# Rebalanced head-key expansion and a finer interleave of attention and feed-forward work across the Activation, Vector and Tensor queues

A Trainium2 kernel in raw Bass, reviewed for correctness before it was run.

## The reference

~~~python
import numpy as np
import jax
import jax.numpy as jnp
def _softmax(x, axis=-1):
    return jax.nn.softmax(x, axis=axis)
def _gelu(x):
    return jax.nn.gelu(x, approximate=True)
def _silu(x):
    return jax.nn.silu(x)
def _sigmoid(x):
    return jax.nn.sigmoid(x)
def _layernorm(x, axis=-1, eps=1e-05):
    m = jnp.mean(x, axis=axis, keepdims=True)
    v = jnp.var(x, axis=axis, keepdims=True)
    return (x - m) / jnp.sqrt(v + eps)
def _scatter_add(tgt, idx, src, axis=0):
    return tgt.at[idx].add(src)
def _segment_sum(src, seg, n):
    return jax.ops.segment_sum(src, seg, n)
kernel_name = 'mk_audio_tower_d1_tok_audfeat1024_r4_018d99'
def setup_inputs(seed: int=0):
    np.random.seed(seed)
    _w = jnp.asarray
    def _rec_inputs():
        import jax
        import jax.numpy as jnp
        _rk = jax.random.key(seed)
        x = -0.000125008 + 0.999885 * jax.random.normal(jax.random.fold_in(_rk, 1), (64, 125, 64), jnp.float32)
        return x
    x = _rec_inputs()
    def _L0_tok_setup():
        import jax, jax.numpy as jnp
        import numpy as np
        from jax import lax
        N_CHANNELS = 64
        FRONTEND_DIM = 256
        TEMPORAL_KERNEL = 32
        TEMPORAL_STRIDE = 4
        GAUSS_SIGMA = 2.0
        GAUSS_KSIZE = int(GAUSS_SIGMA * 4) + 1
        GAUSS_PAD = GAUSS_KSIZE // 2
        LN_EPS = 1e-05
        def _gaussian_kernel():
            t = jnp.arange(GAUSS_KSIZE, dtype=jnp.float32) - (GAUSS_KSIZE - 1) / 2
            g = jnp.exp(-t ** 2 / (2.0 * GAUSS_SIGMA ** 2))
            return g / g.sum()
        def _depthwise_conv1d(x_nct, w_c1k, stride, pad):
            return lax.conv_general_dilated(x_nct, w_c1k, window_strides=(stride,), padding=[(pad, pad)], dimension_numbers=('NCH', 'OIH', 'NCH'), feature_group_count=N_CHANNELS)
        key = jax.random.key(seed)
        k1, k2, k3, k4, k5, k6 = jax.random.split(key, 6)
        B, T, C, D = (16, 2048, N_CHANNELS, FRONTEND_DIM)
        x = jax.random.normal(k1, (B, T, C), dtype=jnp.float32)
        w_temporal = jax.random.normal(k2, (C, 1, TEMPORAL_KERNEL), dtype=jnp.float32) * (1.0 / TEMPORAL_KERNEL)
        w_proj = jax.random.normal(k3, (D, C), dtype=jnp.float32) * (1.0 / np.sqrt(C))
        b_proj = jax.random.normal(k4, (D,), dtype=jnp.float32) * 0.01
        ln_gamma = jnp.ones((D,), dtype=jnp.float32)
        ln_beta = jnp.zeros((D,), dtype=jnp.float32)
        return {'x': x, 'w_temporal': w_temporal, 'w_proj': w_proj, 'b_proj': b_proj, 'ln_gamma': ln_gamma, 'ln_beta': ln_beta}
    _L0_tok_all = _L0_tok_setup()
    _L0_tok_in = {k: v for k, v in _L0_tok_all.items() if k in ('w_temporal', 'w_proj', 'b_proj', 'ln_gamma', 'ln_beta')}
    del _L0_tok_all
    def _L0_attn_setup():
        import jax, jax.numpy as jnp
        import numpy as np
        key = jax.random.key(seed)
        k1, k2, k3 = jax.random.split(key, 3)
        B, S, D, N = (2, 512, 256, 16)
        H = D // N
        x = jax.random.normal(k1, (B, S, D), dtype=jnp.float32)
        W_qkv = jax.random.normal(k2, (N, D, 3 * H), dtype=jnp.float32) / np.sqrt(D).astype(np.float32)
        W_out = jax.random.normal(k3, (N, H, D), dtype=jnp.float32) / np.sqrt(D).astype(np.float32)
        return {'x': x, 'W_qkv': W_qkv, 'W_out': W_out}
    _L0_attn_all = _L0_attn_setup()
    _L0_attn_in = {k: v for k, v in _L0_attn_all.items() if k in ('W_qkv', 'W_out')}
    del _L0_attn_all
    def _L0_ffn_setup():
        import jax, jax.numpy as jnp
        import numpy as np
        B, N, D, E, R, K = (4, 512, 256, 8, 64, 2)
        key = jax.random.key(seed)
        ks = jax.random.split(key, 5)
        scale = 0.02
        return {'x': jax.random.normal(ks[0], (B, N, D), dtype=jnp.float32), 'gate_w': jax.random.normal(ks[1], (D, E), dtype=jnp.float32) * scale, 'Wu': jax.random.normal(ks[2], (E, D, R), dtype=jnp.float32) * scale, 'Wv': jax.random.normal(ks[3], (E, D, R), dtype=jnp.float32) * scale, 'Wo': jax.random.normal(ks[4], (E, R, D), dtype=jnp.float32) * scale}
    _L0_ffn_all = _L0_ffn_setup()
    _L0_ffn_in = {k: v for k, v in _L0_ffn_all.items() if k in ('gate_w', 'Wu', 'Wv', 'Wo')}
    del _L0_ffn_all
    return {'x': x, 'L0_tok_w_temporal': _L0_tok_in['w_temporal'], 'L0_tok_w_proj': _L0_tok_in['w_proj'], 'L0_tok_b_proj': _L0_tok_in['b_proj'], 'L0_tok_ln_gamma': _L0_tok_in['ln_gamma'], 'L0_tok_ln_beta': _L0_tok_in['ln_beta'], 'L0_attn_W_qkv': _L0_attn_in['W_qkv'], 'L0_attn_W_out': _L0_attn_in['W_out'], 'L0_ffn_gate_w': _L0_ffn_in['gate_w'], 'L0_ffn_Wu': _L0_ffn_in['Wu'], 'L0_ffn_Wv': _L0_ffn_in['Wv'], 'L0_ffn_Wo': _L0_ffn_in['Wo']}
def reference(x, L0_tok_w_temporal, L0_tok_w_proj, L0_tok_b_proj, L0_tok_ln_gamma, L0_tok_ln_beta, L0_attn_W_qkv, L0_attn_W_out, L0_ffn_gate_w, L0_ffn_Wu, L0_ffn_Wv, L0_ffn_Wo):
    import jax
    import jax.numpy as jnp
    def _L0_tok_ref(x, w_temporal, w_proj, b_proj, ln_gamma, ln_beta):
        import jax, jax.numpy as jnp
        import numpy as np
        from jax import lax
        N_CHANNELS = 64
        FRONTEND_DIM = 256
        TEMPORAL_KERNEL = 32
        TEMPORAL_STRIDE = 4
        GAUSS_SIGMA = 2.0
        GAUSS_KSIZE = int(GAUSS_SIGMA * 4) + 1
        GAUSS_PAD = GAUSS_KSIZE // 2
        LN_EPS = 1e-05
        def _gaussian_kernel():
            t = jnp.arange(GAUSS_KSIZE, dtype=jnp.float32) - (GAUSS_KSIZE - 1) / 2
            g = jnp.exp(-t ** 2 / (2.0 * GAUSS_SIGMA ** 2))
            return g / g.sum()
        def _depthwise_conv1d(x_nct, w_c1k, stride, pad):
            return lax.conv_general_dilated(x_nct, w_c1k, window_strides=(stride,), padding=[(pad, pad)], dimension_numbers=('NCH', 'OIH', 'NCH'), feature_group_count=N_CHANNELS)
        x_nct = jnp.transpose(x, (0, 2, 1))
        gk = jnp.broadcast_to(_gaussian_kernel()[None, None, :], (N_CHANNELS, 1, GAUSS_KSIZE))
        x_smooth = _depthwise_conv1d(x_nct, gk, stride=1, pad=GAUSS_PAD)
        x_strided = _depthwise_conv1d(x_smooth, w_temporal, stride=TEMPORAL_STRIDE, pad=0)
        x_strided = jnp.transpose(x_strided, (0, 2, 1))
        h = jnp.einsum('btc,dc->btd', x_strided, w_proj) + b_proj
        mu = jnp.mean(h, axis=-1, keepdims=True)
        xc = h - mu
        var = jnp.mean(xc * xc, axis=-1, keepdims=True)
        out = xc * lax.rsqrt(var + LN_EPS) * ln_gamma + ln_beta
        return out
    def _L0_attn_ref(x, W_qkv, W_out):
        import jax, jax.numpy as jnp
        import numpy as np
        B, S, D = x.shape
        head_dim = W_qkv.shape[-1] // 3
        qkv = jnp.einsum('bsd,ndh->bnsh', x, W_qkv)
        q, k, v = jnp.split(qkv, 3, axis=-1)
        scale = jnp.asarray(1.0 / np.sqrt(head_dim), dtype=x.dtype)
        attn = jnp.einsum('bnqh,bnkh->bnqk', q, k) * scale
        mask = jnp.asarray(-10000000000.0, dtype=x.dtype) * (1.0 - jnp.tril(jnp.ones((S, S), dtype=x.dtype)))
        attn = jax.nn.softmax(attn + mask, axis=-1)
        out = jnp.einsum('bnqk,bnkh->bnqh', attn, v)
        out = out.reshape(B, -1, S)
        return jnp.einsum('bds,nhd->bsd', out, W_out)
    def _L0_ffn_ref(x, gate_w, Wu, Wv, Wo):
        import jax, jax.numpy as jnp
        import numpy as np
        B, N, D, E, R, K = (4, 512, 256, 8, 64, 2)
        logits = jnp.einsum('bnd,de->bne', x, gate_w)
        topv, topi = jax.lax.top_k(logits, K)
        w = jax.nn.softmax(topv, axis=-1)
        u = jnp.einsum('bnd,edr->bner', x, Wu)
        v = jnp.einsum('bnd,edr->bner', x, Wv)
        s = jax.nn.silu(u) * v
        Y = jnp.einsum('bner,erd->bned', s, Wo)
        y_sel = jnp.take_along_axis(Y, topi[..., None], axis=2)
        out = jnp.einsum('bnkd,bnk->bnd', y_sel, w)
        return out
    h = _L0_tok_ref(x, L0_tok_w_temporal, L0_tok_w_proj, L0_tok_b_proj, L0_tok_ln_gamma, L0_tok_ln_beta)
    h = h + _L0_attn_ref(_layernorm(h, axis=-1), L0_attn_W_qkv, L0_attn_W_out)
    h = h + _L0_ffn_ref(_layernorm(h, axis=-1), L0_ffn_gate_w, L0_ffn_Wu, L0_ffn_Wv, L0_ffn_Wo)
    return h
_drawn_inputs = setup_inputs
def setup_inputs(seed=0):
    import zlib
    import numpy as np
    out = dict(_drawn_inputs(seed))
    spreads = {'L0_tok_ln_gamma': (1.0, 0.2), 'L0_tok_ln_beta': (0.0, 0.1)}
    factors = {'L0_ffn_gate_w': 8.0, 'L0_ffn_Wu': 8.0, 'L0_ffn_Wv': 8.0, 'L0_ffn_Wo': 8.0}
    for name, (base, spread) in spreads.items():
        noise = np.random.default_rng([zlib.crc32(name.encode()), seed]).standard_normal(out[name].shape)
        drawn = base * np.exp(spread * noise) if base else spread * noise
        out[name] = jnp.asarray(drawn.astype(out[name].dtype))
    for name, factor in factors.items():
        out[name] = (out[name] * factor).astype(out[name].dtype)
    return out
~~~

## The kernel before

This version passed the check below.

Parts that the change does not touch are left out, as marked.

~~~python
from contextlib import ExitStack
import concourse.bass as bass
from concourse import mybir
B, T, C = 64, 125, 64
S, D = 24, 256
NH, HD = 16, 16
E, R = 8, 64
TAPS, STRIDE, GPAD = 32, 4, 4
EPS = 1e-5
G = 4
BG = B // G
TOK = BG * S
NJ = TOK // 128
SG = S // NJ
Q4 = BG // 4
NF = E * R // 128
NP = 4 + NJ
T4 = 4
SPAN = STRIDE * T4 * (S // T4 - 1)
K_DVE, K_ACT = 4, 3
K_POOL = 8 - K_DVE - K_ACT
PAD = 8
F32 = mybir.dt.float32
BF16 = mybir.dt.bfloat16
U32 = mybir.dt.uint32
ALU = mybir.AluOpType
ACT = mybir.ActivationFunctionType
X = mybir.AxisListType.X
def build(nc, x_in, band_in, taps_in, wproj_in, gamma_in, beta_in, wqkv_in, wout_in, gate_in, wup_in, wdown_in,
          constf_in, constb_in, out, v_scratch, o_scratch):
    with ExitStack() as ctx:
        def sb(name, shape, dt=F32):
            return ctx.enter_context(nc.sbuf_tensor(name, shape, dt))
        def sem(name):
            return ctx.enter_context(nc.semaphore(name))
        bank = [ctx.enter_context(nc.psum_tensor(f"bank{i}", [128, 512], F32)) for i in range(8)]
        taps_rep = sb("taps_rep", [T4 * TAPS, C])
        x_sb = sb("x_sb", [T, C // 2, 2, B])
        band = sb("band", [T4 * TAPS, T + SPAN])
        taps = sb("taps", [T4 * TAPS, T4, C])
        wproj = sb("wproj", [C + 1, D])
        gamma = sb("gamma", [128, D])
        beta = sb("beta", [128, D])
        wqkv = sb("wqkv", [128, 2, 3 * D])
        wout = sb("wout", [128, 2, D])
        gate = sb("gate", [128, 2, E])
        wup = sb("wup", [128, 2, 2 * E * R])
        wdown = sb("wdown", [128, NF, D])
        constf = sb("constf", [128, 144])
        constb = sb("constb", [128, 128 + NH * S], BF16)
        ident = constf[:, 0:128]
        headsel = constf[:, 128:136]
        iota = constf[:, 136:144]
        identb = constb[:, 0:128]
        causal = constb[:, 128:128 + NH * S]
        ones = sb("ones", [128, 128])
        neghalf = sb("neghalf", [128, NJ])
        toep = sb("toep", [T, C, S])
# ... lines 59 to 99 left out
        ug = sb("ug", [128, 2, TOK])
        sT = sb("sT", [128, NF, TOK])
        out_sb = sb("out_sb", [128, NJ, D])
        ld_small = sem("ld_small")
# ... lines 104 to 138 left out
        N_ZERO = 3
# ... lines 140 to 145 left out
        YT_BANK = [0, 1, 2, 5]
        block = ctx.enter_context(nc.Block())
        @block.sync
        def _(sp):
# ... lines 150 to 158 left out
            sp.dma_start(gate[:, :, :], gate_in.rearrange("(c p) n -> p c n", p=128)).then_inc(ld_ffn, 16)
            def attend(g):
                sp.wait_ge(act_proj, NP * (g + 1))
                if g >= 1:
                    sp.wait_ge(v_loaded, 64 * g)
# ... lines 164 to 189 left out
            for i in range(G + 1):
                if i < G:
                    attend(i)
                if i >= 1:
                    store(i - 1)
            sp.wait_ge(out_stored, 16 * G)
        @block.gpsimd
        def _(pool):
# ... lines 198 to 202 left out
            def rsqrt(k, n):
# ... lines 204 to 206 left out
                pool.tensor_tensor(rstd[k][:, :], vareps[k][:, :], neghalf[:, :], ALU.pow).then_inc(pool_rstd[k], 1)
            def expand_keys(g, half):
                pool.wait_ge(act_proj, NP * g + half + 1)
                if g >= 1 and half == 0:
                    pool.wait_ge(pe_score, Q4 * g)
                for n in range(K_DVE + K_ACT, 8):
                    pool.tensor_scalar(kexp[:, half, n, :], kT[:, half, :], headsel[:, n:n + 1], None, ALU.mult
                                       ).then_inc(pool_kexp, 1)
            rsqrt(0, 0)
            rsqrt(1, 0)
            for i in range(G + 1):
                if i >= 1:
                    rsqrt(2, i - 1)
                if i < G:
                    expand_keys(i, 0)
                    expand_keys(i, 1)
                if i + 1 < G:
                    rsqrt(0, i + 1)
                    rsqrt(1, i + 1)
        @block.scalar
        def _(act):
            act.dma_start(constf[:, :], constf_in).then_inc(ld_const, 16)
            act.dma_start(constb[:, :], constb_in).then_inc(ld_const, 16)
            act.dma_start(wproj[:, :], wproj_in).then_inc(ld_front, 16)
            act.dma_start(gamma[:, :], gamma_in.partition_broadcast(128)).then_inc(ld_front, 16)
            act.dma_start(beta[:, :], beta_in.partition_broadcast(128)).then_inc(ld_front, 16)
            act.dma_start(wout[:, :, :], wout_in.rearrange("(c p) n -> p c n", p=128)).then_inc(ld_front, 32)
            act.dma_start(wqkv[:, :, :], wqkv_in.rearrange("(c p) n -> p c n", p=128)).then_inc(ld_qkv, 16)
            for k in (0, 2):
                act.wait_ge(pe_toep, k + 1)
                act.copy(toep[:, :, 8 * k:8 * k + 8], bank[k][0:T, :].rearrange("p (t c) -> p c t", t=8)
                         ).then_inc(act_toep, 1)
            for k in range(2):
                act.wait_ge(pe_conv, k + 1)
                act.copy(y_b[:, 16 * k:16 * k + 16, :], bank[3 + k][0:B, 0:16 * S].rearrange("p (c t) -> p c t", t=S)
                         ).then_inc(act_yb, 1)
            for k in range(0, 4, 2):
                act.wait_ge(pe_yT, k + 1)
                for m in range(2):
                    act.copy(*y_rows(k, m)).then_inc(act_yT, 1)
            def copy_wsum():
                act.wait_ge(pe_wsum, 1)
                act.copy(wsum[:, :], bank[5][:, 0:D]).then_inc(act_wsum, 1)
            NJ1 = NP - 3
            def project(g):
                for k in range(NP):
                    act.wait_ge(pe_proj, NP * g + k + 1)
                    p = bank[k % 2]
                    if k < 2:
                        if g >= 1 and k == 0:
                            act.wait_ge(pool_kexp, 2 * K_POOL * g)
                            act.wait_ge(dve_kexp, 2 * K_DVE * g)
                        ins = act.copy(kT[:, k, :], p[:, 0:TOK])
                    elif k < 4:
                        if g >= 1:
                            act.wait_ge(pe_score, Q4 * g)
                        ins = act.mul(qT[:, k - 2, 0:TOK], p[:, 0:TOK], HD ** -0.5)
                    else:
                        if g >= 1:
                            act.wait_ge(v_stored, 16 * g)
                        ins = act.copy(v_sb[:, k - 4, :], p[:, 0:D])
                    ins.then_inc(act_proj, 1)
                    if k >= 3:
                        act.wait_ge(ld_const, 32)
                        act.wait_ge(act_proj, NP * g + 2)
                        for m in range(2 * K_ACT * (k - 3) // NJ1, 2 * K_ACT * (k - 2) // NJ1):
                            half, n = m // K_ACT, K_DVE + m % K_ACT
                            act.activation(kexp[:, half, n, :], kT[:, half, :], ACT.Copy,
                                           scale=headsel[:, n:n + 1]).then_inc(act_kexp, 1)
            def front_zT(n):
                if n >= 1:
                    act.wait_ge(pe_proj, NP * n)
                for k in range(2):
                    act.wait_ge(pe_zT, 2 * n + k + 1)
                    act.copy(zT[:, k, 0:TOK].rearrange("p (b s j) -> p j s b", b=BG, j=NJ),
                             bank[4 + k][:, 0:TOK].rearrange("p (j s b) -> p j s b", j=NJ, s=SG)
                             ).then_inc(act_zT, 1)
            def feed_z2T(c):
                for k in range(2):
                    act.wait_ge(pe_z2T, 2 * c + k + 1)
                    if c >= 1:
                        act.wait_ge(pe_up, 8 * c)
                    act.copy(z2T[:, k, :], bank[4 + k][:, 0:TOK]).then_inc(act_z2T, 1)
            def feed_logit(c):
                act.wait_ge(pe_logit, c + 1)
                act.copy(logitT[:, :], bank[5][0:E, 0:TOK]).then_inc(act_logit, 1)
            def tanh(c, j):
                act.wait_ge(pe_up, 8 * c + 2 * j + 1)
                if j >= 2:
                    act.wait_ge(dve_up, 8 * c + 2 * j - 3)
                act.activation(th[:, j % 2, :], bank[0][:, 0:TOK], ACT.Tanh, scale=0.5).then_inc(act_tanh, 1)
            def exp_gap(c):
                act.wait_ge(dve_gap, c + 1)
                act.activation(egap[:, :], gap[:, :], ACT.Exp).then_inc(act_egap, 1)
            def expand_weights(c):
                act.wait_ge(dve_wt, c + 1)
                if c >= 1:
                    act.wait_ge(pe_wbc, NF * c)
                act.copy(wexp[:, :, :, :], wt[:, :, :].unsqueeze(3).to_broadcast([128, NJ, E, R])
                         ).then_inc(act_wexp, 1)
            def exp_scores(g, u):
                act.wait_ge(dve_sub, Q4 * g + u + 1)
                act.activation(probs[:, u, :], probs[:, u, :], ACT.Exp).then_inc(act_exp, 1)
            def evac_pT(g, u):
                act.wait_ge(pe_pT, Q4 * g + u + 1)
                if g >= 1 and u == 0:
                    act.wait_ge(pe_o, Q4 * g)
                act.copy(pT[:, u, :, :], bank[4][0:4 * S, :].rearrange("p (n q) -> p n q", n=4)
                         ).then_inc(act_pT, 1)
            copy_wsum()
            front_zT(0)
            for i in range(G + 1):
                attend, feed = i < G, i >= 1
                if attend:
                    project(i)
                if attend:
                    exp_scores(i, 0)
                if feed:
                    feed_z2T(i - 1)
                    if attend:
                        exp_scores(i, 1)
                    feed_logit(i - 1)
                    tanh(i - 1, 0)
                elif attend:
                    exp_scores(i, 1)
                if attend:
                    evac_pT(i, 0)
                    exp_scores(i, 2)
                if feed:
                    tanh(i - 1, 1)
                    exp_gap(i - 1)
                if attend:
                    evac_pT(i, 1)
                    exp_scores(i, 3)
                if feed:
                    tanh(i - 1, 2)
                if attend:
                    evac_pT(i, 2)
                if feed:
                    expand_weights(i - 1)
                    tanh(i - 1, 3)
                if attend:
                    evac_pT(i, 3)
                if i + 1 < G:
                    front_zT(i + 1)
        @block.vector
        def _(dve):
            dve.memset(taps[:, :, :], 0.0).then_inc(dve_ones, 1)
            dve.memset(ones[:, :], 1.0).then_inc(dve_ones, 1)
            dve.memset(yT[C:C + 1, :, :, :, :], 1.0).then_inc(dve_ones, 1)
            dve.wait_ge(ld_small, 16 * (1 + T4))
            dve.wait_ge(dve_ones, 1)
            for k in range(T4):
                rows = slice(k * TAPS, (k + 1) * TAPS)
                dve.tensor_copy(taps[rows, k, :], taps_rep[rows, :]).then_inc(dve_taps, 1)
            dve.wait_ge(pe_toep, 2)
            dve.tensor_copy(toep[:, :, 8:16], bank[1][0:T, :].rearrange("p (t c) -> p c t", t=8)).then_inc(dve_toep, 1)
            for k in range(2):
                dve.wait_ge(pe_conv, k + 1)
                dve.tensor_copy(y_b[:, C // 2 + 16 * k:C // 2 + 16 * k + 16, :],
                                bank[3 + k][B:2 * B, 0:16 * S].rearrange("p (c t) -> p c t", t=S)).then_inc(dve_yb, 1)
            for k in range(1, 4, 2):
                dve.wait_ge(pe_yT, k + 1)
                for m in range(2):
                    dve.tensor_copy(*y_rows(k, m)).then_inc(dve_yT, 1)
            def layer_stats(k, n, src):
                for j in range(NJ):
                    dve.bn_stats(stats[k][:, j, :], src(j)).then_inc(dve_stats[k], 1)
                for j in range(NJ):
                    dve.wait_ge(dve_stats[k], NJ * n + j + 1)
                    dve.bn_aggr(meanvar[k][:, j, :], stats[k][:, j, :]).then_inc(dve_mv[k], 1)
            def normalise(k, n, dst, src, done):
                dve.wait_ge(pool_rstd[k], n + 1)
                for j in range(NJ):
                    dve.tensor_scalar(dst(j), src(j), meanvar[k][:, j, 0:1], rstd[k][:, j:j + 1],
                                      ALU.subtract, ALU.mult).then_inc(done, 1)
            def front_stats(n):
                dve.wait_ge(pe_h, NJ * (n + 1))
                layer_stats(0, n, row_tile)
                dve.wait_ge(dve_mv[0], NJ * (n + 1))
                for j in range(NJ):
                    dve.scalar_tensor_tensor(out=h_cent[:, j, :], in0=row_tile(j), scalar=meanvar[0][:, j, 0:1],
# ... lines 389 to 398 left out
            def front_norm2(n):
                if n >= 1:
                    dve.wait_ge(pe_zT, 2 * n)
                normalise(1, n, lambda j: z1[:, j, :], lambda j: hres[:, NJ * n + j, :], dve_z1)
            def expand_keys(g):
                for half in range(2):
                    dve.wait_ge(act_proj, NP * g + half + 1)
                    if g >= 1 and half == 0:
                        dve.wait_ge(pe_score, Q4 * g)
                    for n in range(K_DVE):
                        dve.tensor_scalar(kexp[:, half, n, :], kT[:, half, :], headsel[:, n:n + 1], None, ALU.mult
                                          ).then_inc(dve_kexp, 1)
# ... lines 411 to 438 left out
            def feed_weights(c):
# ... lines 440 to 455 left out
                dve.tensor_tensor(wt[:, :, :], wa[:, :, :], wb[:, :, :], ALU.add).then_inc(dve_wt, 1)
            def feed_gated(c, j):
                dve.wait_ge(act_tanh, NF * c + j + 1)
                dve.scalar_tensor_tensor(out=ug[:, j % 2, :], in0=th[:, j % 2, :], scalar=1.0,
                                         in1=bank[0][:, 0:TOK], op0=ALU.add, op1=ALU.mult).then_inc(dve_up, 1)
# ... lines 461 to 464 left out
                dve.tensor_tensor(sT[:, j, :], ug[:, j % 2, :], bank[1][:, 0:TOK], ALU.mult).then_inc(dve_up, 1)
            def feed_scale(c, j):
                dve.wait_ge(pe_wbc, NF * c + j + 1)
                dve.wait_ge(dve_up, 8 * c + 2 * j + 2)
                dve.tensor_tensor(sT[:, j, :], sT[:, j, :], bank[2 + j % 2][:, 0:TOK], ALU.mult).then_inc(dve_s, 1)
            def feed_out(c):
                if c >= 1:
                    dve.wait_ge(out_stored, 16 * c)
                for j in (2, 0, 1):
                    dve.wait_ge(pe_y, NJ * c + (1 if j == 2 else NJ))
                    dve.tensor_tensor(out_sb[:, j, :], row_tile(j), hres[:, NJ * c + j, :], ALU.add
                                      ).then_inc(dve_y, 1)
            def shift_scores(g, u):
                if g >= 1 and u == 0:
                    dve.wait_ge(pe_pT, Q4 * g)
                sc = bank[2 + u % 2][:, 0:NH * S].rearrange("p (n k) -> p n k", n=NH)
                dve.wait_ge(pe_score, Q4 * g + u + 1)
                dve.tensor_reduce(smax[:, u, :], sc, X, ALU.max).then_inc(dve_max, 1)
                dve.wait_ge(dve_max, Q4 * g + u + 1)
                dve.tensor_tensor(probs[:, u, :].rearrange("p (n k) -> p n k", n=NH), sc,
                                  smax[:, u, :].unsqueeze(2).to_broadcast([128, NH, S]), ALU.subtract
                                  ).then_inc(dve_sub, 1)
            def sum_probs(g, u):
                dve.wait_ge(act_exp, Q4 * g + u + 1)
                dve.tensor_reduce(ssum[:, u, :], probs[:, u, :].rearrange("p (n k) -> p n k", n=NH), X, ALU.add
                                  ).then_inc(dve_sum, 1)
                dve.wait_ge(dve_sum, Q4 * g + u + 1)
                dve.reciprocal(rsum[:, u, :], ssum[:, u, :]).then_inc(dve_rsum, 1)
            def scale_out(g, u):
                dve.wait_ge(dve_rsum, Q4 * g + u + 1)
                if g >= 1 and u == 0:
                    dve.wait_ge(o_stored, 64 * g)
                dve.wait_ge(pe_o, Q4 * g + u + 1)
                dve.tensor_tensor(o_sb[:, u, :, :].rearrange("p h n -> p n h"),
                                  bank[5][:, 0:D].rearrange("p (n h) -> p n h", n=NH),
                                  rsum[:, u, :].unsqueeze(2).to_broadcast([128, NH, HD]), ALU.mult
                                  ).then_inc(dve_o, 1)
            dve.wait_ge(ld_front, 80)
            front_stats(0)
            front_affine(0)
            front_norm2(0)
            dve.wait_ge(ld_const, 32)
            for i in range(G + 1):
                attend, front, feed = i < G, i + 1 < G, i >= 1
                if i == 1:
                    dve.wait_ge(act_wsum, 1)
                if feed:
                    feed_residual(i - 1)
                if attend:
                    expand_keys(i)
                if feed:
                    feed_norm(i - 1)
                if attend:
                    shift_scores(i, 0)
                    shift_scores(i, 1)
                if front:
                    front_stats(i + 1)
                if feed:
                    feed_gated(i - 1, 0)
                if attend:
                    sum_probs(i, 0)
                    shift_scores(i, 2)
                if feed:
                    feed_gate(i - 1)
                    feed_gated(i - 1, 1)
                if attend:
                    scale_out(i, 0)
                    shift_scores(i, 3)
                if feed:
                    feed_weights(i - 1)
                    feed_gated(i - 1, 2)
                if attend:
                    sum_probs(i, 1)
                    scale_out(i, 1)
                if front:
                    front_affine(i + 1)
                if feed:
                    feed_gated(i - 1, 3)
                if attend:
                    sum_probs(i, 2)
                    scale_out(i, 2)
                    sum_probs(i, 3)
                if front:
                    front_norm2(i + 1)
                if feed:
                    feed_scale(i - 1, 0)
                    feed_scale(i - 1, 1)
                if attend:
                    scale_out(i, 3)
                if feed:
                    feed_scale(i - 1, 2)
                    feed_scale(i - 1, 3)
                    feed_out(i - 1)
        @block.tensor
        def _(pe):
            mm = pe.matmul
            pe.wait_ge(ld_small, 16 * (1 + T4))
            pe.wait_ge(dve_taps, T4)
            for k in range(S // T4):
                shift = SPAN - STRIDE * T4 * k
                last = mm(bank[k // 2][0:T, (k % 2) * T4 * C:(k % 2 + 1) * T4 * C], band[:, shift:shift + T],
                          taps[:, :, :].rearrange("j t c -> j (t c)"), start=True, stop=True)
                if k % 2:
                    last.then_inc(pe_toep, 1)
            pe.wait_ge(act_toep, 2)
            pe.wait_ge(dve_toep, 1)
            for c in range(C // 2):
                if c % 8 == 0:
                    pe.wait_ge(ld_x[c // 8], 16)
                for h in range(2):
                    for q in range(2):
                        row = 64 * h + 32 * q
                        last = mm(bank[3 + c // 16][row:row + 32, (c % 16) * S:(c % 16 + 1) * S],
                                  x_sb[:, c, h, 32 * q:32 * q + 32], toep[:, h * C // 2 + c, :],
                                  start=True, stop=True, tile_position=(0, row))
                if c % 16 == 15:
                    last.then_inc(pe_conv, 1)
            pe.wait_ge(ld_const, 32)
            pe.wait_ge(act_yb, 2)
            pe.wait_ge(dve_yb, 2)
            for t in range(S):
                last = pe.transpose(bank[YT_BANK[t // 6]][0:C, (t % 6) * B:(t % 6 + 1) * B], y_b[:, :, t],
                                    ident[0:B, 0:B])
                if t % 6 == 5:
                    last.then_inc(pe_yT, 1)
            def sum_wout():
                for k in range(2):
                    last = mm(bank[5][:, 0:D], ones[:, :], wout[:, k, :], start=(k == 0), stop=(k == 1))
                last.then_inc(pe_wsum, 1)
            def front_h(n):
                if n == 0:
                    pe.wait_ge(act_yT, 4)
                    pe.wait_ge(dve_yT, 4)
                    pe.wait_ge(dve_ones, 3)
                if n >= 3:
                    pe.wait_ge(dve_y, NJ * (n - 2))
                elif n >= 1:
                    pe.wait_ge(dve_cent, NJ * n)
                for j in range(NJ):
                    mm(row_tile(j), yT[:, n, j, :, :].rearrange("c s b -> c (s b)"), wproj[:, :],
                       start=True, stop=True).then_inc(pe_h, 1)
            def front_zT(n):
                pe.wait_ge(dve_z1, NJ * (n + 1))
                if n >= 1:
                    pe.wait_ge(act_pT, Q4 * n)
                    pe.wait_ge(dve_o, Q4 * n)
                else:
                    pe.wait_ge(act_wsum, 1)
                for k in range(2):
                    for j in range(NJ):
                        last = pe.transpose(bank[4 + k][:, 128 * j:128 * j + 128], z1[:, j, 128 * k:128 * k + 128],
                                            ident)
                    last.then_inc(pe_zT, 1)
            def project(g, parts):
                pe.wait_ge(act_zT, 2 * (g + 1))
                for k in parts:
                    if k >= 2:
                        pe.wait_ge(act_proj, NP * g + k - 1)
                    elif g == 1:
                        pe.wait_ge(act_proj, NP * g - k)
                    elif g >= 2:
                        pe.wait_ge(dve_up, 8 * (g - 1) - 1 + k)
                    for d in range(2):
                        if k < 4:
                            last = mm(bank[k % 2][:, 0:TOK], wqkv[:, d, 128 * k:128 * k + 128], zT[:, d, :],
                                      start=(d == 0), stop=(d == 1))
                        else:
                            last = mm(bank[k % 2][:, 0:D], zT[:, d, (k - 4) * 128:(k - 3) * 128],
                                      wqkv[:, d, 2 * D:3 * D], start=(d == 0), stop=(d == 1))
                    last.then_inc(pe_proj, 1)
            def scores(g, u):
                if u == 0:
                    pe.wait_ge(dve_kexp, 2 * K_DVE * (g + 1))
                    pe.wait_ge(act_kexp, 2 * K_ACT * (g + 1))
                    pe.wait_ge(pool_kexp, 2 * K_POOL * (g + 1))
                    pe.wait_ge(pool_zero, N_ZERO)
                    pe.wait_ge(act_proj, NP * g + 4)
                if u >= 2:
                    pe.wait_ge(dve_sub, Q4 * g + u - 1)
                elif g >= 2:
                    pe.wait_ge(dve_s, NF * (g - 1) - 1 + u)
                elif g == 1:
                    pe.wait_ge(dve_sub, Q4 * (g - 1) + 3 + u)
                mm(bank[2 + u % 2][:, 0:NH * S], identb, causal, start=True, stop=True)
                for k in range(2):
                    for b4 in range(4):
                        b = 4 * u + b4
                        last = mm(bank[2 + u % 2][32 * b4:32 * b4 + 32, 192 * k:192 * k + 192],
                                  qT[:, k, b * S:b * S + 32], kexp[:, k, :, b * S:(b + 1) * S],
                                  start=False, stop=True, skip_group_check=True, tile_position=(0, 32 * b4))
                last.then_inc(pe_score, 1)
            def transpose_probs(g, u):
                pe.wait_ge(act_exp, Q4 * g + u + 1)
                if u >= 1:
                    pe.wait_ge(act_pT, Q4 * g + u)
                elif g >= 1:
                    pe.wait_ge(act_z2T, 2 * g)
                else:
# ... lines 663 to 667 left out
            def attend_out(g, u):
                pe.wait_ge(act_pT, Q4 * g + u + 1)
                pe.wait_ge(v_loaded, 64 * (g + 1))
                if u >= 1:
                    pe.wait_ge(dve_o, Q4 * g + u)
                elif g >= 1:
                    pe.wait_ge(dve_logits, g)
                else:
                    pe.wait_ge(act_zT, 2)
                for n in range(4):
                    for b4 in range(4):
                        last = mm(bank[5][32 * b4:32 * b4 + 32, 64 * n:64 * n + 64],
                                  pT[:, u, n, 32 * b4:32 * b4 + 32], vdiag[:, 4 * u + b4, :, n, :],
                                  start=True, stop=True, tile_position=(0, 32 * b4))
                last.then_inc(pe_o, 1)
            def feed_z2T(c):
                pe.wait_ge(dve_z2, NJ * (c + 1))
                if c + 1 < G:
                    pe.wait_ge(act_zT, 2 * (c + 2))
                else:
                    pe.wait_ge(act_pT, Q4 * G)
                    pe.wait_ge(dve_o, Q4 * G)
                for k in range(2):
                    for j in range(NJ):
                        last = pe.transpose(bank[4 + k][:, 128 * j:128 * j + 128], z2[:, j, 128 * k:128 * k + 128],
                                            ident)
                    last.then_inc(pe_z2T, 1)
            def feed_logit(c):
                pe.wait_ge(act_z2T, 2 * (c + 1))
                for k in range(2):
                    last = mm(bank[5][0:E, 0:TOK], gate[:, k, :], z2T[:, k, :], start=(k == 0), stop=(k == 1))
                last.then_inc(pe_logit, 1)
            def feed_logits(c):
                pe.wait_ge(act_logit, c + 1)
                for j in range(NJ):
                    last = pe.transpose(bank[5][:, E * j:E * j + E], logitT[:, 128 * j:128 * j + 128],
                                        ident[0:E, 0:E])
                last.then_inc(pe_logits, 1)
            def feed_up(c, j):
                for m in range(2):
                    if j >= 1:
                        pe.wait_ge(dve_up, 8 * c + 2 * j + m - 1)
                    elif c + 1 < G:
                        pe.wait_ge(act_proj, NP * (c + 2) - m)
                    else:
                        pe.wait_ge(dve_up, 8 * c - 1 + m)
                    for k in range(2):
                        col = m * E * R + 128 * j
                        last = mm(bank[m][:, 0:TOK], wup[:, k, col:col + 128], z2T[:, k, :],
                                  start=(k == 0), stop=(k == 1))
                    last.then_inc(pe_up, 1)
            def feed_spread(c, j):
                pe.wait_ge(act_wexp, c + 1)
                if j >= 2:
                    pe.wait_ge(dve_s, NF * c + j - 1)
                elif c + 1 < G:
                    pe.wait_ge(dve_sub, Q4 * (c + 1) + 3 + j)
                else:
                    pe.wait_ge(dve_s, NF * c - 1 + j)
                for m in range(NJ):
                    last = pe.transpose(bank[2 + j % 2][:, 128 * m:128 * m + 128],
                                        wexp[:, m, 2 * j:2 * j + 2, :].rearrange("p e r -> p (e r)"), ident)
                last.then_inc(pe_wbc, 1)
            def feed_down(c):
                pe.wait_ge(dve_s, NF * (c + 1))
                if c + 2 < G:
                    pe.wait_ge(dve_cent, NJ * (c + 3))
                elif c >= 1:
                    pe.wait_ge(dve_y, NJ * c)
                for j in (2, 0, 1):
                    for k in range(NF):
                        last = mm(row_tile(j), sT[:, k, 128 * j:128 * j + 128], wdown[:, k, :],
                                  start=(k == 0), stop=(k == NF - 1))
                    last.then_inc(pe_y, 1)
            pe.wait_ge(ld_front, 80)
            front_h(0)
            sum_wout()
            front_zT(0)
            pe.wait_ge(ld_qkv, 16)
            for i in range(G + 1):
                attend, front, feed = i < G, i + 1 < G, i >= 1
                if attend:
                    project(i, range(4))
                if front:
                    front_h(i + 1)
                if attend:
                    project(i, range(4, NP))
                    scores(i, 0)
                if i == 1:
                    pe.wait_ge(ld_ffn, 48)
                if feed:
                    feed_z2T(i - 1)
                if attend:
                    scores(i, 1)
                if feed:
                    feed_logit(i - 1)
                    feed_up(i - 1, 0)
                if attend:
                    transpose_probs(i, 0)
                    scores(i, 2)
                if feed:
                    feed_logits(i - 1)
                    feed_up(i - 1, 1)
                if attend:
                    attend_out(i, 0)
                    transpose_probs(i, 1)
                    scores(i, 3)
                if feed:
                    feed_up(i - 1, 2)
                if attend:
                    attend_out(i, 1)
                    transpose_probs(i, 2)
                if feed:
                    feed_up(i - 1, 3)
                if attend:
                    attend_out(i, 2)
                    transpose_probs(i, 3)
                if feed:
                    feed_spread(i - 1, 0)
                    feed_spread(i - 1, 1)
                if attend:
                    attend_out(i, 3)
                if feed:
                    feed_spread(i - 1, 2)
                    feed_spread(i - 1, 3)
                if front:
                    front_zT(i + 1)
                if feed:
                    feed_down(i - 1)
def shape_constants(np):
    size = 2 * GPAD + 1
    t = np.arange(size, dtype=np.float32) - np.float32((size - 1) / 2)
    g = np.exp(-t ** 2 / np.float32(2.0 * 2.0 ** 2)).astype(np.float32)
    g = (g / g.sum(dtype=np.float32)).astype(np.float32)
    band = np.zeros((T4 * TAPS, T + SPAN), np.float32)
    for k in range(T4):
        for j in range(TAPS):
            for i in range(size):
                v = SPAN - GPAD + STRIDE * k + j + i
                if 0 <= v < T + SPAN:
                    band[k * TAPS + j, v] = g[i]
    constf = np.zeros((128, 144), np.float32)
    constf[:, 0:128] = np.eye(128)
    for p in range(128):
        constf[p, 128 + p // HD] = 1.0
    constf[:, 136:144] = np.arange(8)
    from concourse import mybir as mb
    constb = np.zeros((128, 128 + NH * S), mb.dt.np(mb.dt.bfloat16))
    constb[:, 0:128] = np.eye(128)
    for p in range(128):
        q = p % 32
        if q < S:
            for n in range(NH):
                constb[p, 128 + n * S + q + 1:128 + (n + 1) * S] = -1e10
    return band, constf, constb
def kernel(**inputs):
    import numpy as np
    import concourse.bacc as bacc
    from concourse import mybir as mb
    from concourse.bass_utils import run_bass_kernel_spmd as run
    a = {k: np.asarray(v) for k, v in inputs.items()}
    band, constf, constb = shape_constants(np)
    wqkv = a["L0_attn_W_qkv"].reshape(NH, D, 3, HD)
# ... lines 831 to 848 left out
    nc = bacc.Bacc("TRN2", target_bir_lowering=False, num_devices=1)
    feed, args = {}, []
    for name, v in arrays.items():
        v = np.ascontiguousarray(v)
        feed[f"in_{name}"] = v
        args.append(nc.dram_tensor(f"in_{name}", v.shape, mb.dt.from_np(v.dtype), kind="ExternalInput").ap())
    args.append(nc.dram_tensor("out_0", (B, S, D), F32, kind="ExternalOutput").ap())
    args.append(nc.dram_tensor("v_scratch", (NJ, 128, D), F32).ap())
    args.append(nc.dram_tensor("o_scratch", (Q4, 128, D), F32).ap())
    build(nc, *args)
    r = run(nc, [feed], core_ids=[0])
    return r.results[0]["out_0"]
~~~

## The change

The change moves one head of the key expansion from the Activation engine to the Vector engine, so DVE expands five heads, ACT two and Pool one. It then reorders the steady-state trip: the projections and the first two score tiles run back to back, and each `feed_up` after the first is split into its two halves, bank 0 and bank 1. The halves are spread between the attention steps of the next group. The ACT and DVE queues are reordered to match, so that tanh, gating and softmax work fill each other's waits.

~~~diff
--- before.py
+++ after.py
@@ -16,9 +16,9 @@
 NF = E * R // 128
 NP = 4 + NJ
 T4 = 4
 SPAN = STRIDE * T4 * (S // T4 - 1)
-K_DVE, K_ACT = 4, 3
+K_DVE, K_ACT = 5, 2
 K_POOL = 8 - K_DVE - K_ACT
 PAD = 8
 F32 = mybir.dt.float32
 BF16 = mybir.dt.bfloat16
@@ -246,9 +246,9 @@
                     act.copy(*y_rows(k, m)).then_inc(act_yT, 1)
             def copy_wsum():
                 act.wait_ge(pe_wsum, 1)
                 act.copy(wsum[:, :], bank[5][:, 0:D]).then_inc(act_wsum, 1)
-            NJ1 = NP - 3
+            ACT_KEYS = [0, 2, 3, K_ACT + 1, 2 * K_ACT]
             def project(g):
                 for k in range(NP):
                     act.wait_ge(pe_proj, NP * g + k + 1)
                     p = bank[k % 2]
@@ -268,9 +268,9 @@
                     ins.then_inc(act_proj, 1)
                     if k >= 3:
                         act.wait_ge(ld_const, 32)
                         act.wait_ge(act_proj, NP * g + 2)
-                        for m in range(2 * K_ACT * (k - 3) // NJ1, 2 * K_ACT * (k - 2) // NJ1):
+                        for m in range(ACT_KEYS[k - 3], ACT_KEYS[k - 2]):
                             half, n = m // K_ACT, K_DVE + m % K_ACT
                             act.activation(kexp[:, half, n, :], kT[:, half, :], ACT.Copy,
                                            scale=headsel[:, n:n + 1]).then_inc(act_kexp, 1)
             def front_zT(n):
@@ -320,21 +320,20 @@
                 if attend:
                     project(i)
                 if attend:
                     exp_scores(i, 0)
+                    exp_scores(i, 1)
                 if feed:
                     feed_z2T(i - 1)
-                    if attend:
-                        exp_scores(i, 1)
                     feed_logit(i - 1)
                     tanh(i - 1, 0)
-                elif attend:
-                    exp_scores(i, 1)
                 if attend:
                     evac_pT(i, 0)
+                if feed:
+                    tanh(i - 1, 1)
+                if attend:
                     exp_scores(i, 2)
                 if feed:
-                    tanh(i - 1, 1)
                     exp_gap(i - 1)
                 if attend:
                     evac_pT(i, 1)
                     exp_scores(i, 3)
@@ -343,11 +342,12 @@
                 if attend:
                     evac_pT(i, 2)
                 if feed:
                     expand_weights(i - 1)
+                if attend:
+                    evac_pT(i, 3)
+                if feed:
                     tanh(i - 1, 3)
-                if attend:
-                    evac_pT(i, 3)
                 if i + 1 < G:
                     front_zT(i + 1)
         @block.vector
         def _(dve):
@@ -507,54 +507,55 @@
             for i in range(G + 1):
                 attend, front, feed = i < G, i + 1 < G, i >= 1
                 if i == 1:
                     dve.wait_ge(act_wsum, 1)
+                if attend:
+                    expand_keys(i)
                 if feed:
                     feed_residual(i - 1)
                 if attend:
-                    expand_keys(i)
+                    shift_scores(i, 0)
                 if feed:
                     feed_norm(i - 1)
                 if attend:
-                    shift_scores(i, 0)
                     shift_scores(i, 1)
                 if front:
                     front_stats(i + 1)
                 if feed:
                     feed_gated(i - 1, 0)
                 if attend:
                     sum_probs(i, 0)
+                if feed:
+                    feed_gated(i - 1, 1)
+                if attend:
                     shift_scores(i, 2)
                 if feed:
                     feed_gate(i - 1)
-                    feed_gated(i - 1, 1)
                 if attend:
                     scale_out(i, 0)
+                    sum_probs(i, 1)
                     shift_scores(i, 3)
                 if feed:
                     feed_weights(i - 1)
+                if attend:
+                    scale_out(i, 1)
+                if feed:
                     feed_gated(i - 1, 2)
                 if attend:
-                    sum_probs(i, 1)
-                    scale_out(i, 1)
+                    sum_probs(i, 2)
                 if front:
                     front_affine(i + 1)
-                if feed:
-                    feed_gated(i - 1, 3)
-                if attend:
-                    sum_probs(i, 2)
+                if attend:
                     scale_out(i, 2)
                     sum_probs(i, 3)
+                    scale_out(i, 3)
+                if feed:
+                    feed_gated(i - 1, 3)
                 if front:
                     front_norm2(i + 1)
                 if feed:
-                    feed_scale(i - 1, 0)
-                    feed_scale(i - 1, 1)
-                if attend:
-                    scale_out(i, 3)
-                if feed:
-                    feed_scale(i - 1, 2)
-                    feed_scale(i - 1, 3)
+                    for j in range(NF):
+                        feed_scale(i - 1, j)
                     feed_out(i - 1)
         @block.tensor
         def _(pe):
             mm = pe.matmul
@@ -614,11 +615,11 @@
                     for j in range(NJ):
                         last = pe.transpose(bank[4 + k][:, 128 * j:128 * j + 128], z1[:, j, 128 * k:128 * k + 128],
                                             ident)
                     last.then_inc(pe_zT, 1)
-            def project(g, parts):
+            def project(g):
                 pe.wait_ge(act_zT, 2 * (g + 1))
-                for k in parts:
+                for k in range(NP):
                     if k >= 2:
                         pe.wait_ge(act_proj, NP * g + k - 1)
                     elif g == 1:
                         pe.wait_ge(act_proj, NP * g - k)
@@ -702,10 +703,10 @@
                 for j in range(NJ):
                     last = pe.transpose(bank[5][:, E * j:E * j + E], logitT[:, 128 * j:128 * j + 128],
                                         ident[0:E, 0:E])
                 last.then_inc(pe_logits, 1)
-            def feed_up(c, j):
-                for m in range(2):
+            def feed_up(c, j, parts=(0, 1)):
+                for m in parts:
                     if j >= 1:
                         pe.wait_ge(dve_up, 8 * c + 2 * j + m - 1)
                     elif c + 1 < G:
                         pe.wait_ge(act_proj, NP * (c + 2) - m)
@@ -746,51 +747,53 @@
             pe.wait_ge(ld_qkv, 16)
             for i in range(G + 1):
                 attend, front, feed = i < G, i + 1 < G, i >= 1
                 if attend:
-                    project(i, range(4))
+                    project(i)
+                    scores(i, 0)
+                    scores(i, 1)
+                if i == 1:
+                    pe.wait_ge(ld_ffn, 48)
+                if feed:
+                    feed_z2T(i - 1)
                 if front:
                     front_h(i + 1)
-                if attend:
-                    project(i, range(4, NP))
-                    scores(i, 0)
-                if i == 1:
-                    pe.wait_ge(ld_ffn, 48)
-                if feed:
-                    feed_z2T(i - 1)
-                if attend:
-                    scores(i, 1)
                 if feed:
                     feed_logit(i - 1)
                     feed_up(i - 1, 0)
                 if attend:
                     transpose_probs(i, 0)
+                if feed:
+                    feed_up(i - 1, 1, [0])
+                if attend:
                     scores(i, 2)
                 if feed:
                     feed_logits(i - 1)
-                    feed_up(i - 1, 1)
                 if attend:
                     attend_out(i, 0)
+                if feed:
+                    feed_up(i - 1, 1, [1])
+                if attend:
                     transpose_probs(i, 1)
                     scores(i, 3)
                 if feed:
-                    feed_up(i - 1, 2)
+                    feed_up(i - 1, 2, [0])
                 if attend:
                     attend_out(i, 1)
                     transpose_probs(i, 2)
                 if feed:
-                    feed_up(i - 1, 3)
+                    feed_up(i - 1, 2, [1])
                 if attend:
                     attend_out(i, 2)
                     transpose_probs(i, 3)
                 if feed:
-                    feed_spread(i - 1, 0)
-                    feed_spread(i - 1, 1)
+                    feed_up(i - 1, 3, [0])
                 if attend:
                     attend_out(i, 3)
                 if feed:
-                    feed_spread(i - 1, 2)
-                    feed_spread(i - 1, 3)
+                    feed_up(i - 1, 3, [1])
+                    for j in range(NF):
+                        feed_spread(i - 1, j)
                 if front:
                     front_zT(i + 1)
                 if feed:
                     feed_down(i - 1)
~~~

## The check

The check is the build for the chip, then a run in the instruction-level simulator with its race detector on. The run must end, and the outputs must be finite and agree with the reference within bounds. The ways it can end:

A. it passes
B. a data race: two accesses to the same memory (SBUF, PSUM or DRAM) that nothing orders, a PSUM bank conflict among them
C. a semaphore race: a wait that different increments can meet, or an increment or clear that is not ordered with a wait and can change what the wait sees
D. deadlock or hang: instructions wait on each other for ever, whether the build finds the cycle, the simulator stops, or the run times out
E. NaN or inf turns up in an output or on the way
F. wrong values: finite, but they differ from the reference by more than the check allows
G. a read of memory that was never written or still holds another tile's data, or an access out of bounds
H. the build refuses the kernel: no space, an operand or instruction that the hardware rules do not allow, or a check of the builder such as low-precision accumulation
I. the chip stops the program with an error

## The review, before the run

The kernel is raw Bass with in-order engine queues and hand-written semaphores, so reordering chiefly risks a cross-engine wait cycle. Below, i is the trip, c = i-1, and attention group g = i.

**Key expansion counts: safe.** `ACT_KEYS` evaluates to [0, 2, 3, 3, 4]. The four passes k = 3..6 therefore issue m = 0,1 / 2 / none / 3, which is 4 = 2*K_ACT. ACT covers heads 5 and 6, DVE 0..4 and Pool 7, and every wait uses the same constants. `kT` overwrites still wait on `pool_kexp` and `dve_kexp`. `kexp` overwrites still wait on `pe_score`.

**Pool against DVE: safe.** `rsqrt(2, i-1)` precedes Pool's `expand_keys(i)`. DVE runs `feed_residual(i-1)` before `shift_scores(i, 0)`, so the scores can get their Pool keys.

**Banks 2 and 3: safe.** `scores(i, 0)` and `scores(i, 1)` wait on `dve_s` or on the previous group's `dve_sub`. Later tiles wait on `dve_sub`. All the spreads now follow all the scores.

**Row tiles: safe.** `front_h(i+1)` keeps its `dve_cent`/`dve_y` waits, and `feed_down` still waits for `dve_cent, NJ * (c + 3)` or `dve_y`.

**`pe_up` numbering: safe.** The split calls still issue in the order (j,0), (j,1), so half m of j is increment 8c+2j+m+1. The `dve_up` waits still protect banks 0 and 1.

**Banks 4 and 5: ordered, but this is where the queues meet.** Bank 5 passes through z2T, logit, logits and attention output. `attend_out(g, 0)` protects the logits with `pe.wait_ge(dve_logits, g)`.

Trip i = 1, c = 0:

- PE order is `feed_up(0, 0)`, `transpose_probs(1, 0)`, `feed_up(0, 1, [0])`, `scores(1, 2)`, `feed_logits(0)`, `attend_out(1, 0)`, then `feed_up(0, 1, [1])`.
- DVE order is `feed_gated(0, 0)`, `sum_probs(1, 0)`, `feed_gated(0, 1)`, `shift_scores(1, 2)`, then `feed_gate(0)`.

`feed_gated(0, 1)` has two instructions. The first reads bank 0 after `act_tanh`; tanh needs `pe_up` 3, which PE supplies through the `[0]` half.

The second is `dve.tensor_tensor(sT[:, j, :], ug[:, j % 2, :], bank[1][:, 0:TOK], ALU.mult)`. It reads the other half. The visible waits cover only bank 0, so the omitted lines just before it must hold the wait for `pe_up` = 8c+2j+2 = 4. Without that wait the earlier version would have raced.

`pe_up` 4 comes only from `feed_up(0, 1, [1])`, which PE issues after `attend_out(1, 0)`. That call needs `dve_logits` ≥ 1. The logits are read out of bank 5 in `feed_gate(0)`: its body is omitted, but it is the only step between `pe_logits` and the `dve_gap` that `exp_gap` waits for. On DVE it now comes after `feed_gated(0, 1)`.

The cycle is:

- DVE holds in `feed_gated(0, 1)` for `pe_up` 4.
- PE holds in `attend_out(1, 0)` for `dve_logits` 1.
- Each increment sits behind the other engine's blocked instruction.

The earlier version had no such cycle. PE issued both halves of `feed_up(i-1, 1)` before `attend_out(i, 0)`, and DVE ran `feed_gate` before `feed_gated(i-1, 1)`. Either order alone would break it; the change reverses both.

ACT cannot help, because it supplies neither count. Trip 0 has no feed and the last trip has no `attend_out`, so trip 1 is the first to stop.

**Later halves: safe.** `feed_gated(c, 2)` follows `scale_out(i, 1)` on DVE. PE issues `feed_up(c, 2, [1])` after `attend_out(i, 1)` and `transpose_probs(i, 2)`, neither of which needs that gating. `feed_gated(c, 3)` follows `scale_out(i, 3)`, and its second half follows `attend_out(i, 3)`.

**Numerics, shapes and space: safe.** Arithmetic and allocations are unchanged apart from which engine multiplies by the head selector.

The least trust belongs to the placement of `feed_up(i - 1, 1, [1])` after `attend_out(i, 0)`, together with `feed_gated(i - 1, 1)` before `feed_gate(i - 1)`.

Chances: A 4%, B 2%, C 1%, D 91%, E 0.5%, F 0.5%, G 0.5%, H 0.4%, I 0.1%.

Forecast: D

## The result

The version deadlocked.

~~~text
DeadlockException: Deadlock detected!
simulate(): machine quiescent with 60 timeline(s) still parked — deadlock:
  core 0 I-100: parked on SemWait { wait: SyncWait { sync_type: semaphore, id: 178, ant_name: Some("dve_o"), wait_mode: sem_ge_imm, wait_value: Some(5), wait_reg: None }, receive_overhead_ns: 0 }
  core 0 I-1799: parked on DeviceAcquire { device: Engine { engine: PE, component: WAIT_STAGE }, role: OTHER, parts: DeviceParts { mask: 65535, mode: 0 } }
  core 0 I-1799: parked on SemWait { wait: SyncWait { sync_type: semaphore, id: 162, ant_name: Some("dve_logits"), wait_mode: sem_ge_imm, wait_value: Some(1), wait_reg: None }, receive_overhead_ns: 29 }
  core 0 I-1800: parked on DeviceAcquire { device: Engine { engine: PE, component: WAIT_STAGE }, role: OTHER, parts: DeviceParts { mask: 65535, mode: 0 } }
  core 0 I-1801: parked on DeviceAcquire { device: Engine { engine: PE, component: WAIT_STAGE }, role: OTHER, parts: DeviceParts { mask: 65535, mode: 0 } }
  core 0 I-1802: parked on DeviceAcquire { device: Engine { engine: PE, component: WAIT_STAGE }, role: OTHER, parts: DeviceParts { mask: 65535, mode: 0 } }
  core 0 I-1803: parked on DeviceAcquire { device: Engine { engine: PE, component: WAIT_STAGE }, role: OTHER, parts: DeviceParts { mask: 65535, mode: 0 } }
  core 0 I-1804: parked on DeviceAcquire { device: Engine { engine: PE, component: WAIT_STAGE }, role: OTHER, parts: DeviceParts { mask: 65535, mode: 0 } }
  core 0 I-1805: parked on DeviceAcquire { device: Engine { engine: PE, component: WAIT_STAGE }, role: OTHER, parts: DeviceParts { mask: 65535, mode: 0 } }
  core 0 I-1806: parked on DeviceAcquire { device: Engine { engine: PE, component: WAIT_STAGE }, role: OTHER, parts: DeviceParts { mask: 65535, mode: 0 } }
  core 0 I-1807: parked on DeviceAcquire { device: Engine { engine: PE, component: ISSUE_QUEUE }, role: OTHER, parts: DeviceParts { mask: 65535, mode: 0 } }
  core 0 I-226: parked on SemWait { wait: SyncWait { sync_type: semaphore, id: 156, ant_name: Some("dve_mv1"), wait_mode: sem_ge_imm, wait_value: Some(9), wait_reg: None }, receive_overhead_ns: 35 }
  core 0 I-228: parked on DeviceAcquire { device: Engine { engine: Pool, component: WAIT_STAGE }, role: OTHER, parts: DeviceParts { mask: 65535, mode: 0 } }
  core 0 I-230: parked on DeviceAcquire { device: Engine { engine: Pool, component: WAIT_STAGE }, role: OTHER, parts: DeviceParts { mask: 65535, mode: 0 } }
  core 0 I-232: parked on DeviceAcquire { device: Engine { engine: Pool, component: WAIT_STAGE }, role: OTHER, parts: DeviceParts { mask: 65535, mode: 0 } }
[cut]
~~~

## The repair

A later version passed the same check. Against the failing version:

~~~diff
--- before.py
+++ after.py
@@ -518,24 +518,22 @@
                     feed_norm(i - 1)
                 if attend:
                     shift_scores(i, 1)
                 if front:
                     front_stats(i + 1)
                 if feed:
                     feed_gated(i - 1, 0)
                 if attend:
                     sum_probs(i, 0)
-                if feed:
+                    shift_scores(i, 2)
+                if feed:
+                    feed_gate(i - 1)
                     feed_gated(i - 1, 1)
-                if attend:
-                    shift_scores(i, 2)
-                if feed:
-                    feed_gate(i - 1)
                 if attend:
                     scale_out(i, 0)
                     sum_probs(i, 1)
                     shift_scores(i, 3)
                 if feed:
                     feed_weights(i - 1)
                 if attend:
                     scale_out(i, 1)
                 if feed:
@@ -762,23 +760,21 @@
                     feed_up(i - 1, 0)
                 if attend:
                     transpose_probs(i, 0)
                 if feed:
                     feed_up(i - 1, 1, [0])
                 if attend:
                     scores(i, 2)
                 if feed:
                     feed_logits(i - 1)
+                    feed_up(i - 1, 1, [1])
                 if attend:
                     attend_out(i, 0)
-                if feed:
-                    feed_up(i - 1, 1, [1])
-                if attend:
                     transpose_probs(i, 1)
                     scores(i, 3)
                 if feed:
                     feed_up(i - 1, 2, [0])
                 if attend:
                     attend_out(i, 1)
                     transpose_probs(i, 2)
                 if feed:
                     feed_up(i - 1, 2, [1])
~~~

## Which parts matter

Each of these was run through the same check:

- only the part of the repair at lines 527 to 529 (from `if feed:`) of the failing version: deadlocked, as before
- only the part of the repair at lines 533 to 533 (from `if attend:`) of the failing version: deadlocked, as before
- only the part of the repair at lines 771 to 775 (from `if attend:`) of the failing version: passed the check

## Why

The fault is a wait cycle between the Tensor and Vector queues. Two placements in the steady-state loop make it, and both are new in this change.

**Tensor queue, trip i = 1 (c = 0), in code order:**
- `feed_up(i - 1, 1, [0])`
- `scores(i, 2)`
- `feed_logits(i - 1)`
- `attend_out(i, 0)`
- `feed_up(i - 1, 1, [1])`

**Vector queue, same trip, in code order:**
- `feed_gated(i - 1, 0)`
- `sum_probs(i, 0)`
- `feed_gated(i - 1, 1)`
- `shift_scores(i, 2)`
- `feed_gate(i - 1)`
- `scale_out(i, 0)`

On the Vector queue, the second multiply of `feed_gated(0, 1)` reads `bank[1][:, 0:TOK]`. The matmuls that fill that bank are the m = 1 half of `feed_up(0, 1)`, whose increment takes `pe_up` to 8·0 + 2·1 + 1 + 1 = 4. The wait itself is not printed; it must lie in the lines left out (461 to 464), because the data requires it.

On the Tensor queue that half stands behind `attend_out(1, 0)`. For u = 0 and g = 1, that call executes `pe.wait_ge(dve_logits, g)`, a wait for 1.

`dve_logits` belongs to the step that takes the logits out of bank 5 for the gate. The increment is also in lines left out, and `feed_gate(0)` is the only visible step that fits. It stands behind `feed_gated(0, 1)` on the Vector queue. So the Vector queue holds for `pe_up`, the Tensor queue holds for `dve_logits`, and each increment lies behind the other's stopped instruction.

The tool's lines agree:
- `I-1799` is parked on `dve_logits` ≥ 1 with PE instructions queued behind it. The value 1 is g, so this is `attend_out(1, 0)`.
- `dve_o` ≥ 5 is Q4·1 + 0 + 1, the increment of `scale_out(1, 0)`, which follows the stopped Vector step.
- `dve_mv1` ≥ 9 is NJ·3 with NJ = 3. That fits the statistics of group 2, which `front_affine(2)` (body left out) would make, still further down the Vector queue.

**What repairs it.** The part at lines 771 to 775 passed alone. It moves `feed_up(i - 1, 1, [1])` to directly after `feed_logits(i - 1)`, ahead of `attend_out(i, 0)`. Its own wait is `dve_up` ≥ 8·0 + 2 + 1 − 1 = 2, which `feed_gated(0, 0)` has already supplied. `pe_up` 4 then no longer depends on `dve_logits`, so the Vector queue can run on to `feed_gate(0)`. This removes an edge of the cycle; it does not merely silence a checker.

**The Vector half of the repair.** It restores `feed_gate(i - 1)` before `feed_gated(i - 1, 1)`. Its two parts, at 527 to 529 and at 533, each deadlocked alone. The printed line numbers fit a split in which the first deletes the early `feed_gated(i - 1, 1)` and the second inserts the late one.

On that reading, the first alone drops the call and starves `dve_up`. The second alone leaves the early, blocking call in place. Neither run tests the move as a whole. By the wait arithmetic the whole Vector move alone should also break the cycle: not run. The runs show it is not needed once the Tensor part is in.

**Unrelated lines.** The 5/2/1 key split, `ACT_KEYS`, the Activation reorder, the moved `front_h` and the other split halves stay in the version that passed.

**Not settled.** The Vector engine's own parked line is cut from the message, and the bodies that hold the `pe_up` wait and the `dve_logits` increment are left out.

## On a chip

Yes, it would hang: the cycle lies in the program order of two queues and in semaphore counts, so timing cannot dissolve it. The Trainium skill ("Debugging Trainium Hangs") names an unsatisfiable set of semaphore waits as a cause of kernel hangs. Its TensorE page says matmuls stay in program order and only weight loads are pulled ahead, so the later matmul half could not overtake the stopped one; the kernel was not run on a chip.

## The review in hindsight

The review was right in letter, place and trip. The deciding step was to write the Tensor and Vector orders of trip 1 side by side and follow two counts: "PE holds in `attend_out(1, 0)` for `dve_logits` 1", with `pe_up` 4 issued only behind it. The tool's parked PE wait shows exactly that semaphore and value.

It also inferred the hidden `pe_up` wait from the read of bank 1 and from the earlier version being free of races, and said so openly. Comparing with the earlier orders gave it both reversals.

Its remark "Either order alone would break it" is confirmed by a run for the Tensor side only. For the Vector side it rests on the arithmetic, since the two part runs do not clearly test that move as a whole.

Its "Later halves: safe" is borne out by the Tensor part alone passing, because that version kept the other split halves and the Vector order.

## What to carry to other kernels

When a producer step is split in two and other work is put between the halves, check every wait of that work against the consumer's queue. If the consumer needs both halves before it reaches the increment that the inserted work waits for, the two queues lock. Write the two engines' orders for the first trip where all branches are active side by side, and place each awaited increment before judging a reorder. A reorder that is harmless on one queue can close a cycle with a reorder on another, and moving one of the two can be enough to open it.
